# A change to a kernel

A Trainium2 kernel in Tile. Each change is traced through the code before it is run; then its result is given, and at the end why.

## The inputs

The reference program's inputs, by name, type and shape:

~~~text
x: float32 [1, 512, 512]
ctx_1024: float32 [1, 8192, 512]
itok_BxS_0_4095: int32 [1, 512]
itok_BxS2_1_4095: int32 [1, 8192]
L0_xattn_W_q: float32 [512, 512]
L0_xattn_b_q: float32 [512]
L0_xattn_W_kv: float32 [512, 1024]
L0_xattn_b_kv: float32 [1024]
L0_xattn_W_o: float32 [512, 512]
L0_xattn_b_o: float32 [512]
L0_attn_w_qkv: float32 [512, 1536]
L0_attn_w_o: float32 [512, 512]
L0_attn_log_scale: float32 [16]
L0_ffn_router_w: float32 [32, 512]
L0_ffn_router_bias: float32 [32]
L0_ffn_gate_w: float32 [32, 128, 512]
L0_ffn_up_w: float32 [32, 128, 512]
L0_ffn_down_w: float32 [32, 512, 128]
L0_ffn_sgate_w: float32 [512, 512]
L0_ffn_sup_w: float32 [512, 512]
L0_ffn_sdown_w: float32 [512, 512]
~~~

## The kernel

This version passes the check below. Parts that the changes do not touch are left out, as marked.

~~~python
import numpy as np
import concourse.bass as bass
import concourse.bacc as _bacc
import concourse.tile as tile
from concourse import mybir
from concourse.bass_utils import run_bass_kernel_spmd
F32 = mybir.dt.float32
F32R = mybir.dt.float32r
F16 = mybir.dt.float16
I32 = mybir.dt.int32
U32 = mybir.dt.uint32
AF = mybir.ActivationFunctionType
ALU = mybir.AluOpType
AX = mybir.AxisListType
PSUM = bass.MemoryType.PSUM
ENGINES = {mybir.EngineType.PE}
DRAM = bass.MemoryType.DRAM
# ... lines 18 to 21 left out
BT = 256
NB = T2 // BT
E = 32
SCALE = float(1.0 / np.sqrt(32.0))
MROW = 64.0
TWO_PI_1 = 6.28125
TWO_PI_2 = float(np.floor((2 * np.pi - TWO_PI_1) * 2.0**20) / 2.0**20)
TWO_PI_3 = float(np.float32(2 * np.pi - TWO_PI_1 - TWO_PI_2))
INV_2PI = float(np.float32(1 / (2 * np.pi)))
MAGIC = 12582912.0
PI_LO = 3.1415925
HALF_PI = float(np.float32(np.pi / 2))
LN2_HI = 0.693359375
LN2_LO = float(np.float32(np.log(2.0) - 0.693359375))
ZEROS_IM = (14.134725142, 21.022039639, 25.01085758, 30.424876126, 32.935061588, 37.586178159,
            40.918719012, 43.327073281, 48.005150881, 49.773832478, 52.970321478, 56.446247697,
            59.347044003, 60.831778525, 65.112544048, 67.079810529)
C_ID = 0
C_EJ = 128
# ... lines 41 to 47 stand in the diff
    c[:, C_ID:C_ID + 128] = np.eye(128)
    m = np.arange(32)
    for j in range(4):
        c[:, C_EJ + 32 * j:C_EJ + 32 * j + 32] = (m % 4 == j)[None, :]
        c[:, C_SEL + 128 * j:C_SEL + 128 * j + 128] = p[:, None] == (32 * (p // 32) + j)[None, :]
    rope = np.float32(1) / (10000.0 ** (np.arange(0, 32, 2) / 32)).astype(np.float32)
    gamma = np.asarray(ZEROS_IM, np.float32)
    c[:, C_FREQ] = rope[p % 16]
# ... lines 56 to 62 stand in the diff
    r = np.zeros((4, 8192), np.float16)
    r[2:4] = MROW
    return r
# ... lines 66 to 71 stand in the diff
    def __init__(self, pool, bufs):
        self.pool, self.bufs = pool, bufs
    def tile(self, shape, dtype, **kw):
        kw.setdefault("bufs", self.bufs)
        return self.pool.tile(shape, dtype, **kw)
class Kernel:
    def __init__(self, tc, nc, t, nb=NB, dbg=None):
        self.tc, self.nc, self.t, self.nb, self.dbg = tc, nc, t, nb, dbg or {}
        self.limit = 1.0e30
    def pool(self, name, bufs=1, side="left", space=None):
        kw = {} if space is None else {"space": space}
        return self.tc.tile_pool(name=name, bufs=bufs, side=side, reuse_waits="tile", **kw)
    def split(self, hi, lo, src, lo_eng=None, hi_eng=None):
        nc = self.nc
        if hi_eng is None:
            nc.scalar.copy(hi, src)
        else:
            hi_eng.tensor_copy(hi, src)
        (lo_eng or nc.vector).tensor_tensor(lo, src, hi if hi.dtype == F16 else hi.bitcast(F32), ALU.subtract)
    def mm3(self, out, terms, start=True, stop=True):
        n = len(terms)
        for i, (lh, ll, rh, rl) in enumerate(terms):
            self.nc.tensor.matmul(out, lh, rh, start=start and i == 0, stop=False)
            self.nc.tensor.matmul(out, lh, rl, start=False, stop=False)
            self.nc.tensor.matmul(out, ll, rh, start=False, stop=stop and i == n - 1)
    def sincos(self, cos, sin, ang, pool, tag, n, eng):
        nc = self.nc
        k = pool.tile([128, n], F32, tag=tag, name="sc_k")
        hp = self.cst[:, C_FREQ + 2:C_FREQ + 3]
        eng.tensor_scalar(k[:], ang, INV_2PI, MAGIC, ALU.mult, ALU.add)
        eng.tensor_scalar(k[:], k[:], MAGIC, None, ALU.subtract)
        for c in (TWO_PI_1, TWO_PI_2, TWO_PI_3):
            eng.scalar_tensor_tensor(ang, k[:], -c, ang, ALU.mult, ALU.add)
# ... lines 105 to 109 left out
    def ln_stats(self, xs, pool):
        nc = self.nc
        n = len(xs)
        mv = pool.tile([128, n, 2], F32, tag="ln_mv", name="ln_mv", bufs=2)
        for i, x in enumerate(xs):
            st = pool.tile([128, 6], F32, tag="ln_st", name="ln_st", bufs=2)
            nc.vector.bn_stats(st[:], x)
            nc.vector.bn_aggr(mv[:, i, :], st[:])
        v = pool.tile([128, 3, n], F32, tag="ln_v", name="ln_v", bufs=2)
        v, y, w = v[:, 0, :], v[:, 1, :], v[:, 2, :]
        nc.vector.tensor_scalar(v, mv[:, :, 1], 1e-5, None, ALU.add)
        nc.vector.tensor_scalar(y.bitcast(I32), v.bitcast(I32), 1, None, ALU.logical_shift_right)
        nc.vector.tensor_scalar(y.bitcast(I32), y.bitcast(I32), -1.0, float(0x5F3759DF), ALU.mult, ALU.add)
        for _ in range(4):
            nc.vector.tensor_tensor(w, y, y, ALU.mult)
            nc.vector.scalar_tensor_tensor(w, w, -0.5, v, ALU.mult, ALU.mult)
            nc.vector.scalar_tensor_tensor(y, w, 1.5, y, ALU.add, ALU.mult)
        return [(mv[:, i, 0:1], y[:, i:i + 1]) for i in range(n)]
    def lnT_chunk(self, c, xh, xl, x, pool, psum, tag, stats=None):
        nc = self.nc
        xn = pool.tile([128, 512], F32, tag="xn", name="xn", bufs=2)
        mean, rstd = stats or self.ln_stats([x], pool)[0]
        nc.vector.tensor_scalar(xn[:], x, mean, rstd, ALU.subtract, ALU.mult)
        ps = psum.tile([128, 4, 128], F32, tag=tag, name="lnT")
        for kc in range(4):
# ... lines 135 to 146 left out
        ps = pool.tile([128, 512], F32, tag="proj", name="kps")
# ... lines 148 to 150 left out
    def krot(self, kab, cs, out, n=BT):
        for _ in self.krot_steps(kab, cs, out, n):
            pass
    def krot_steps(self, kab, cs, out, n=BT):
# ... lines 155 to 157 left out
        t1 = self.kpool.tile([128, 2, 2, n], F32, tag="t1", name="t1")
        t2 = self.kpool.tile([128, 2, 2, n], F32, tag="t2", name="t2")
# ... lines 160 to 166 left out
        hl = self.kpool.tile([128, 2, 2, 2, n], F16, tag="hl", name="hl", bufs=2)
# ... lines 168 to 170 left out
        for g in range(2):
            nc.sync.dma_start(out[:, g], hl[:, g].rearrange("p a b n -> p (a b) n"))
    def stack(self, src, dst, order, heads=slice(0, 16)):
        v = src.rearrange("(h i) x t -> x i h t", i=16)
        for r, x in enumerate(order):
# ... lines 176 to 180 left out
    def load_cs(self, b, eng=None):
        cs = self.cpool.tile([128, 2, BT], F32, tag="cs", name="cs", bufs=3)
        for g in range(8):
            (eng or self.nc.gpsimd).dma_start(cs[16 * g:16 * g + 16, :, :], self.cs16[:, :, b * BT:(b + 1) * BT])
        return cs
    def vpiece(self, c, cc, half, st):
        hi, lo = c
        if half == 0:
            st[cc] = st["pool"].tile([128, 512], F32, tag="proj", name="vps")
        ps, t = st[cc], slice(cc * 128, cc * 128 + 128)
        self.mm3(ps[:], [(hi[:, kc, t], lo[:, kc, t], self.wv[0][:, kc, :], self.wv[1][:, kc, :])
                         for kc in ((0, 1), (2, 3))[half]], start=half == 0, stop=half == 1)
        if half == 1:
            v = self.vpool.tile([128, 512], F32, tag="v", name="v", bufs=8)
            self.nc.scalar.copy(v[:], ps[:])
            st.setdefault("v", []).append(v)
    def build(self):
        tc, nc, t = self.tc, self.nc, self.t
        with (self.pool("top") as top, tc.tile_pool(name="dram", bufs=1, space=DRAM) as dpool):
            self.dpool = dpool
            cst = top.tile([128, C_END], F32, name="cst")
            nc.scalar.dma_start(cst[:], t["cst"])
            self.cst = cst
            self.ident = cst[:, C_ID:C_ID + 128]
# ... lines 205 to 211 stand in the diff
            self.xattn()
# ... lines 213 to 223 stand in the diff
                nc.vector.tensor_copy(flag[:], gs[0:1, :])
            ok = nc.values_load(flag[0:1, 0:1], min_val=0, max_val=1,
                                skip_runtime_bounds_check_because="the flag is the result of a comparison")
            with tc.If(ok == 0):
                self.xattn_general()
                self.attn(True)
                self.ffn()
    def load_split(self, pool, staging, name, tag, lo_eng=None, n=512, pieces=1, hi_eng=None):
# ... lines 232 to 236 left out
        for i in range(pieces):
            s = slice(i * step, (i + 1) * step)
            raw = staging[0].tile([128, step, n], F32, tag=staging[1], name=name + "_raw", bufs=staging[2])
# ... lines 240 to 242 left out
    def xattn(self):
# ... lines 244 to 246 left out
        att = left.__enter__()
        right = [self.pool("proj", side="right")]
        self.wp = self.cpool = self.kpool = wp = right[0].__enter__()
        self.vpool = att
        qst = att.tile([128, 16, 512], F16, name="qst")
        ksts = [att.tile([128, 16, BT], F16, name=f"kst{i}") for i in range(3)]
        self.cpool = _Bufs(wp, 2)
        with self.pool("pro") as pro, self.pool("prop", 4, space=PSUM) as prop:
            pos = pro.tile([128, 1280], I32, tag="s4", name="pos")
            nc.gpsimd.dma_start(pos[:, 0:768], t["ypos"][0:1, 0:768].to_broadcast([128, 768]))
            nc.gpsimd.dma_start(pos[:, 768:1280], t["xpos"].to_broadcast([128, 512]))
# ... lines 258 to 270 left out
            xh = pro.tile([128, 4, 512], F32R, tag="s6", name="xh")
            xl = pro.tile([128, 4, 512], F32R, tag="s7", name="xl")
# ... lines 273 to 276 left out
            csa = pro.tile([128, 2, 1280], F32, tag="s2", name="csa")
# ... lines 278 to 326 left out
        with self.pool("loop") as lp:
# ... lines 328 to 332 left out
            spp = spc.__enter__()
# ... lines 334 to 354 left out
            for b in range(nb):
# ... lines 356 to 372 left out
                for u in range(8):
                    cc, j = divmod(u, 4)
# ... lines 375 to 428 left out
    def norm_split(self, pvo, psl, pool, psum, tag, bv, k):
        nc = self.nc
        oh = pool.tile([128, 4, 512], F32R, tag="oh", name="oh")
# ... lines 432 to 457 left out
        for kc in range(4):
# ... lines 459 to 463 left out
    def tables(self, pool):
        nc, t = self.nc, self.t
        pos = pool.tile([128, 1024], I32, tag="s3", name="cpos")
# ... lines 467 to 470 left out
        cs = pool.tile([128, 2, 1024], F32, tag="s6", name="ccs")
# ... lines 472 to 476 left out
        apos = pool.tile([128, 512], F32, tag="xn", name="apos", bufs=2)
        nc.gpsimd.dma_start(apos[:], t["cst2"])
# ... lines 479 to 481 left out
        for g in range(2):
            nc.vector.tensor_scalar(ang[:, g, :], apos[:], self.cst[:, C_FREQ + 1:C_FREQ + 2], es[:, g:g + 1],
                                    ALU.mult, ALU.mult)
        cs = pool.tile([128, 2, 1024], F32, tag="s7", name="acs_sb")
        self.sincos(cs[:, 0, :], cs[:, 1, :], ang[:].rearrange("p g t -> p (g t)"), pool, "s3", 1024, nc.vector)
        nc.gpsimd.dma_start(self.acs[:].rearrange("p (c g) t -> p c (g t)", c=2), cs[:])
    def oproj_chunk(self, c, OT, w, res, out, psum, tag):
        oh, ol = OT
        ps = psum.tile([128, 512], F32, tag=tag, name="o")
        q = slice(c * 128, c * 128 + 128)
        self.mm3(ps[:], [(oh[:, j, q], ol[:, j, q], w[0][:, j, :], w[1][:, j, :]) for j in range(4)])
        self.nc.vector.tensor_tensor(out, ps[:], res, ALU.add)
    def oln(self, OT, w, res, xh, xl, pool, psum):
        for c in range(4):
            self.oproj_chunk(c, OT, w, res[:, c, :], res[:, c, :], psum, "o")
            self.lnT_chunk(c, xh, xl, res[:, c, :], pool, psum, "tr")
    def attn(self, gen):
        tc, nc, t = self.tc, self.nc, self.t
        xpc = self.pool("xp")
        xp = xpc.__enter__()
        self.xpc = xpc
        atc = self.pool("at")
        at = atc.__enter__()
        x = xp.tile([128, 4, 512], F32, name="xres")
        bo = xp.tile([128, 512], F32, name="bo")
        nc.sync.dma_start(x[:], t["x"])
        nc.sync.dma_start(bo[:], t["bo"].to_broadcast([128, 512]))
# ... lines 509 to 515 stand in the diff
        mask, id16 = mk[:, 0:128], mk[:, 128:256]
        qst = at.tile([128, 16, 512], F16, name="qst2")
# ... lines 518 to 529 stand in the diff
            for g in range(2):
                ps = {}
                for w in range(2):
                    ps[w] = psp.tile([128, 2, 512], F32, tag="qk", name="qk")
                for half in range(2):
                    tk = slice(half * 256, half * 256 + 256)
                    for w in range(2):
                        for ab in range(2):
                            o = w * 512 + (g * 2 + ab) * 128
                            self.mm3(ps[w][:, ab, tk], [(wh[:, kc, o:o + 128], wl[:, kc, o:o + 128],
                                                         xh[:, kc, tk], xl[:, kc, tk]) for kc in range(4)])
# ... lines 541 to 558 stand in the diff
                for h in range(16):
                    for qc in range(4):
                        n = 128 * (qc + 1)
                        q = slice(qc * 128, qc * 128 + 128)
                        ps = gmp.tile([128, 512], F32, tag="proj", name="m2ps")
                        nc.tensor.matmul(ps[:, :n], qst[0:96, h, q], kst[0:96, h, :n], start=True, stop=True)
                        nc.vector.tensor_reduce(m[:, qc, h:h + 1], ps[:, :n], AX.X, ALU.max)
                self.put_rows(m, qst, gm, gmp)
        at2c = self.pool("at2")
# ... lines 568 to 574 stand in the diff
                q0 = c * 128
                P = at2.tile([128, 4, 512], F32, tag="P2", name="P2", bufs=2)
                for jj in range(4):
                    h = 4 * j + jj
                    if c == 0 and not gen:
                        ps = spp.tile([128, 512], F32, tag="s", name="ref2")
                        nc.tensor.matmul(ps[96:97, :], kst[0:96, h, 0:1], qst[0:96, h, :], start=True, stop=True,
                                         tile_position=(0, 96))
                        if jj % 2:
                            nc.vector.tensor_scalar(qst[96:97, h, :], ps[96:97, :], -1.0 / MROW, None, ALU.mult)
                        else:
                            nc.scalar.activation(qst[96:97, h, :], ps[96:97, :], AF.Copy, scale=-1.0 / MROW)
                    ps = spp.tile([128, 512], F32, tag="s", name="s2")
                    nc.tensor.matmul(ps[:, q0:], kst[0:98, h, q0:q0 + 128], qst[0:98, h, q0:], start=True, stop=False)
# ... lines 589 to 600 stand in the diff
                    nc.tensor.matmul(pv[32 * jj:32 * jj + 32, q0:], vs[:, c, 128 * j + 32 * jj:128 * j + 32 * jj + 32],
                                     P[:, jj, q0:], start=c == 0, stop=c == 3)
                a = acc[:, 4 * j:4 * j + 4, q0:]
                if c == 0:
                    nc.vector.tensor_copy(a, P[:, :, q0:])
                else:
                    nc.vector.tensor_tensor(a, a, P[:, :, q0:], ALU.add)
                if c == 3:
                    nc.scalar.copy(pvo[:, j, :], pv[:])
            def l_unit(j):
                for c in range(4):
                    nc.tensor.matmul(psl[32 * c:32 * c + 32, :], self.cst[:, C_EJ + 32 * j:C_EJ + 32 * j + 32],
                                     acc[:, 4 * j + c, :], start=j == 0, stop=j == 3)
            prev, pv = None, {}
            for j in range(4):
# ... lines 616 to 626 stand in the diff
                        l_unit(j - 1)
                    prev = (j, c, P, pv[j])
            pv_unit(*prev)
            l_unit(3)
            self.OT = self.norm_split(pvo, psl, self.ow, spp, "s", None, None if gen else 1)
        at2c.__exit__(None, None, None)
        atc.__exit__(None, None, None)
    def open_o(self, name):
        self.owc = self.pool("ow_" + name, side="right")
        self.ow = self.owc.__enter__()
        self.wo = self.load_split(self.ow, (self.ow, "st", 2), name, "wo", self.nc.gpsimd, pieces=4, hi_eng=self.nc.vector)
    def open_qkv(self):
        self.wqc = self.pool("wqkv", side="right")
        self.aw = self.wqc.__enter__()
    def put_rows(self, m, qst, pool, psum):
        nc = self.nc
        mt = psum.tile([128, 512], F32, tag="proj", name="mt")
        for qc in range(4):
            nc.tensor.transpose(mt[0:16, qc * 128:qc * 128 + 128], m[:, qc, :], self.ident)
        mh = pool.tile([16, 2, 512], F16, tag="mh", name="mh")
        nc.vector.tensor_scalar(mh[:, 0, :], mt[0:16, :], -1.0 / MROW, None, ALU.mult)
        nc.vector.scalar_tensor_tensor(mh[:, 1, :], mt[0:16, :], -1.0 / MROW, mh[:, 0, :], ALU.mult, ALU.subtract)
        md = self.dpool.tile([16, 2, 512], F16, tag="md", name="md")
        nc.sync.dma_start(md[:], mh[:])
        nc.sync.dma_start(qst[96:98, :, :], md[:].rearrange("h r q -> r h q"))
    def xattn_general(self):
        tc, nc, t = self.tc, self.nc, self.t
        with (self.pool("gatt") as gp, self.pool("genp", 2, space=PSUM) as pp):
            self.kpool = self.vpool = gp
            self.cpool = _Bufs(gp, 1)
            qst = gp.tile([128, 16, 512], F16, name="gqst")
            kst = gp.tile([128, 16, BT], F16, name="gkst")
            self.stack(self.qd[:], qst, QORDER)
            nc.sync.dma_start(kst[96:98, :, :], t["rows"][2:4, 0:4096].rearrange("o (h q) -> o h q", q=BT))
# ... lines 661 to 667 left out
            def keys(b):
                raw = self.cpool.tile([128, 4, BT], F32, tag="raw", name="raw")
                nc.sync.dma_start(raw[:], t["ctx"][bass.ds(b * 128, 128), :, :])
                cs = self.cpool.tile([128, 2, BT], F32, tag="cs", name="cs")
# ... lines 672 to 695 left out
            with tc.For_i(0, self.nb, 1) as b:
# ... lines 697 to 702 left out
                for j in range(4):
                    pv = pp.tile([128, 512], F32, tag="gpv", name="gpv")
                    for cc in range(2):
                        P = gp.tile([128, 4, 512], F32, tag="P", name="gP")
                        for jj in range(4):
                            ps = pp.tile([128, 512], F32, tag="proj", name="gs")
                            nc.tensor.matmul(ps[:], kst[0:98, 4 * j + jj, cc * 128:cc * 128 + 128],
                                             qst[0:98, 4 * j + jj, :], start=True, stop=True)
                            nc.scalar.activation(P[:, jj, :], ps[:], AF.Exp, scale=SCALE)
                        for jj in range(4):
                            o = 128 * j + 32 * jj
                            nc.tensor.matmul(pv[32 * jj:32 * jj + 32, :], st["v"][cc][:, o:o + 32], P[:, jj, :],
                                             start=cc == 0, stop=cc == 1)
                        for jj in range(4):
                            nc.tensor.matmul(psl[32 * jj:32 * jj + 32, :],
                                             self.cst[:, C_EJ + 32 * j:C_EJ + 32 * j + 32], P[:, jj, :],
                                             start=cc == 0 and j == 0, stop=cc == 1 and j == 3)
                    nc.vector.tensor_tensor(pvo[:, j, :], pvo[:, j, :], pv[:], ALU.add)
                nc.vector.tensor_tensor(pls[:], pls[:], psl[:], ALU.add)
            wkc.__exit__(None, None, None)
            self.open_qkv()
            self.open_o("wo")
            self.load_qkv()
            self.OT = self.norm_split(pvo, pls, self.ow, pp, "proj", self.bv, None)
    def exp_exact(self, out, x, pool):
# ... lines 728 to 731 left out
        nc.vector.tensor_scalar(k[:], x[:], float(np.float32(1 / np.log(2.0))), MAGIC, ALU.mult, ALU.add)
        nc.vector.tensor_scalar(k[:], k[:], MAGIC, None, ALU.subtract)
        nc.vector.scalar_tensor_tensor(r[:], k[:], -LN2_HI, x[:], ALU.mult, ALU.add)
        nc.vector.scalar_tensor_tensor(r[:], k[:], -LN2_LO, r[:], ALU.mult, ALU.add)
        co = [1 / 5040, 1 / 720, 1 / 120, 1 / 24, 1 / 6, 0.5, 1.0]
        nc.vector.tensor_scalar(out[:], r[:], 1 / 40320, co[0], ALU.mult, ALU.add)
        for c in co[1:] + [1.0]:
            nc.vector.tensor_tensor(out[:], out[:], r[:], ALU.mult)
            nc.vector.tensor_scalar(out[:], out[:], c, None, ALU.add)
        nc.vector.tensor_scalar(k[:], k[:], 127.0, 8388608.0, ALU.add, ALU.mult)
# ... lines 742 to 747 stand in the diff
        with (self.pool("ff") as ff, self.pool("ffw", 2) as fw,
              self.pool("ffp", 2, space=PSUM) as fp):
            xh = ff.tile([128, 4, 512], F32R, name="xh3")
            xl = ff.tile([128, 4, 512], F32R, name="xl3")
            self.oln(self.OT, self.wo, x, xh, xl, ff, fp)
            self.owc.__exit__(None, None, None)
            if "x2" in self.dbg:
                nc.sync.dma_start(self.dbg["x2"], x[:])
            rw = ff.tile([128, 4, 32], F32, name="rw")
            nc.sync.dma_start(rw[:], t["rw"])
            rb = ff.tile([128, 32], F32, name="rb")
            nc.sync.dma_start(rb[:], t["rb"].to_broadcast([128, 32]))
            xt = ff.tile([128, 4, 512], F32, name="xt3")
            nc.vector.tensor_tensor(xt[:], xh[:].bitcast(F32), xl[:].bitcast(F32), ALU.add)
            W = ff.tile([128, 4, 32], F32, name="W")
            wd = self.dpool.tile([32, 512], F32, tag="wd", name="wd")
            wt = ff.tile([32, 512], F32, name="wt")
            for c in range(4):
                q = slice(c * 128, c * 128 + 128)
                ps = fp.tile([128, 512], F32, tag="tr", name="rps")
                for kc in range(4):
                    nc.tensor.matmul(ps[:, :32], xt[:, kc, q], rw[:, kc, :], start=kc == 0, stop=kc == 3)
                lg = ff.tile([128, 32], F32, tag="lg", name="lg", bufs=2)
                nc.vector.tensor_tensor(lg[:], ps[:, :32], rb[:], ALU.add)
                m8 = ff.tile([128, 8], F32, tag="m8", name="m8", bufs=2)
                i8 = ff.tile([128, 8], U32, tag="i8", name="i8", bufs=2)
                f8 = ff.tile([128, 8], F32, tag="f8", name="f8", bufs=2)
                sm = ff.tile([128, 4], F32, tag="sm", name="sm", bufs=2)
                nc.vector.tensor_reduce(sm[:, 0:1], lg[:], AX.X, ALU.max)
                nc.vector.tensor_scalar(sm[:, 0:1], sm[:, 0:1], -1.0, None, ALU.mult)
                ex = ff.tile([128, 32], F32, tag="ex", name="ex", bufs=2)
                nc.scalar.activation(ex[:], lg[:], AF.Exp, bias=sm[:, 0:1], accum_out=sm[:, 1:2])
                nc.vector.reciprocal(sm[:, 1:2], sm[:, 1:2])
# ... lines 781 to 788 left out
                iota = self.cst[:, C_IOTA:C_IOTA + 32]
                tmp = ff.tile([128, 32], F32, tag="tmp", name="tmp", bufs=2)
# ... lines 791 to 802 left out
            for e in range(-4, E):
                first, last = e == -4, e == E - 1
                wgt = fw.tile([128, 3, 512], F32, tag="ew", name="ew")
                nc.sync.dma_start(wgt[:], t["we"][e] if e >= 0 else t["ws"][e + 4])
                wh = fw.tile([128, 3, 512], F32R, tag="ewh", name="ewh")
                wl = fw.tile([128, 3, 512], F32R, tag="ewl", name="ewl")
                for i in range(3):
                    self.split(wh[:, i, :], wl[:, i, :], wgt[:, i, :])
                gu = []
# ... lines 812 to 816 left out
                sg = fw.tile([128, 512], F32, tag="sg", name="sg")
                nc.scalar.activation(sg[:], gu[0][:], AF.Silu)
                hh = fw.tile([128, 512], F32, tag="hh", name="hh")
                nc.vector.tensor_tensor(hh[:], gu[1][:], sg[:], ALU.mult)
                if e >= 0:
                    wb = fw.tile([128, 512], F32, tag="wb", name="wb")
                    nc.sync.dma_start(wb[:], wd[e:e + 1, :].to_broadcast([128, 512]))
                    nc.vector.tensor_tensor(hh[:], hh[:], wb[:], ALU.mult)
                hi = fw.tile([128, 512], F32R, tag="hi", name="hi")
                lo = fw.tile([128, 512], F32R, tag="lo", name="lo")
                self.split(hi[:], lo[:], hh[:])
                for c in range(4):
                    q = slice(c * 128, c * 128 + 128)
                    self.mm3(outs[c][:], [(hi[:, q], lo[:, q], wh[:, 2, :], wl[:, 2, :])], start=first, stop=last)
            for c in range(4):
                o = fw.tile([128, 512], F32, tag="o", name="o")
                nc.vector.tensor_tensor(o[:], outs[c][:], x[:, c, :], ALU.add)
                nc.sync.dma_start(t["out"][c * 128:c * 128 + 128, :], o[:])
            foc.__exit__(None, None, None)
        self.xpc.__exit__(None, None, None)
def _perm_half(w):
    return w.reshape(w.shape[:-1] + (2, 8, 2, 16)).swapaxes(-3, -2).reshape(w.shape)
def _perm_pair(w):
    a = w.reshape(w.shape[:-1] + (2, 8, 16, 2))
    return np.moveaxis(a, -1, -3).reshape(w.shape)
def _kc(w):
    return np.ascontiguousarray(w.reshape(4, 128, w.shape[-1]).transpose(1, 0, 2))
def layout(x, ctx_1024, itok_BxS_0_4095, itok_BxS2_1_4095, L0_xattn_W_q, L0_xattn_b_q, L0_xattn_W_kv,
# ... lines 845 to 847 left out
    a = np.asarray
    wkv, bkv, wqkv = a(L0_xattn_W_kv), a(L0_xattn_b_kv), a(L0_attn_w_qkv)
    col = lambda v: a(v).reshape(4, 128).T
    g, u, d = a(L0_ffn_gate_w), a(L0_ffn_up_w), a(L0_ffn_down_w)
    sg, su, sd = (a(v).reshape(-1, 512) for v in (L0_ffn_sgate_w, L0_ffn_sup_w, L0_ffn_sdown_w))
    def ex(w):
        return w.reshape(w.shape[0], 128, 4, 128).transpose(0, 3, 2, 1).reshape(w.shape[0], 128, 512)
# ... lines 855 to 861 stand in the diff
        "xpos": a(itok_BxS_0_4095).reshape(1, S), "ypos": a(itok_BxS2_1_4095).reshape(8, 1024),
        "wq": _kc(_perm_half(a(L0_xattn_W_q))), "wk": _kc(_perm_half(wkv[:, :512])), "wv": _kc(wkv[:, 512:]),
        "xb": np.ascontiguousarray(np.concatenate([col(_perm_half(bkv[:512])), col(_perm_half(a(L0_xattn_b_q))),
                                                   col(bkv[512:])], 1)),
        "wo": _kc(a(L0_xattn_W_o)), "bo": a(L0_xattn_b_o).reshape(1, 512),
        "wqkv": _kc(np.concatenate([_perm_pair(wqkv[:, :512]), _perm_pair(wqkv[:, 512:1024]), wqkv[:, 1024:]], 1)),
        "wao": _kc(a(L0_attn_w_o)),
        "ls": np.ascontiguousarray(np.repeat(a(L0_attn_log_scale).reshape(2, 8), 16, axis=1).T),
        "rw": _kc(np.ascontiguousarray(a(L0_ffn_router_w).T)), "rb": a(L0_ffn_router_bias).reshape(1, 32),
        "we": np.ascontiguousarray(we), "ws": np.ascontiguousarray(ws),
    }
def kernel(**inputs):
    arrays = layout(**inputs)
    nc = _bacc.Bacc("TRN2", target_bir_lowering=False, num_devices=1)
    t = {n: nc.dram_tensor(n, a.shape, mybir.dt.from_np(a.dtype), kind="ExternalInput").ap()
         for n, a in arrays.items()}
    t["out"] = nc.dram_tensor("out", (S, D), F32, kind="ExternalOutput").ap()
# ... lines 879 to 882 left out
    return np.asarray(res.results[0]["out"]).reshape(1, S, D)
~~~

## The check

Each version is built for the chip and then run in the instruction-level simulator with its race detector on. The run must end, and the outputs must be finite and agree with the reference within bounds. A version can fail by a data race, a semaphore race, a deadlock, NaN or inf, wrong values, a read of memory that it has not written, or a refusal by the build. The simulator fills memory that was never written with NaN and refuses most reads of bytes that still belong to an earlier tile. Tile gives a tile its slot at its first write; tiles of one tag take their slots in the order in which the code first writes them, while other ready work may be reordered; a deadlock over slots is found when the kernel is built.

## Change 1, to the kernel above

~~~diff
--- before.py
+++ after.py
@@ -41,7 +41,16 @@
 C_SEL = C_EJ + 128
 C_FREQ = C_SEL + 512
 C_IOTA = C_FREQ + 4
-C_END = C_IOTA + 32
+C_ALT = C_IOTA + 32
+C_PART = C_ALT + 32
+C_END = C_PART + 4
+NFLOAT = 8
+NSLOT = E + NFLOAT
+R_LT = 0
+R_ONE = 128
+R_SLOT = 256
+R_TOK = 384
+R_END = 388
 def _consts():
     c = np.zeros((128, C_END), np.float32)
     p = np.arange(128)
@@ -56,7 +65,17 @@
     c[:, C_FREQ + 1] = (np.float32(1.0) / (gamma / gamma[0]))[p % 16]
     c[:, C_FREQ + 2] = HALF_PI
     c[:, C_IOTA:C_IOTA + 32] = np.arange(32)[None, :]
+    c[:, C_ALT:C_ALT + 32] = (E - 1) * 128 - 128 * np.arange(32)[None, :]
+    c[:, C_PART] = p
     return c
+def _route():
+    p = np.arange(128)
+    r = np.zeros((128, R_END), np.float16)
+    r[:, R_LT:R_LT + 128] = p[:, None] < p[None, :]
+    r[:, R_ONE:R_ONE + 128] = 1
+    r[:, R_SLOT:R_SLOT + 128] = p[None, :] + 1
+    r[:, R_TOK:R_TOK + 4] = p[:, None] + 128 * np.arange(4)[None, :]
+    return r
 def _consts2():
     return np.ascontiguousarray(np.broadcast_to(np.arange(512, dtype=np.float32), (128, 512)))
 def _rows():
@@ -66,6 +85,9 @@
 def _mask():
     p = np.arange(128)
     return np.concatenate([np.where(p[:, None] > p[None, :], -30000.0, 0.0), np.eye(128)], 1).astype(np.float16)
+RING = 8
+ORDER = ([("s", 0), ("s", 1)] + [("e", i) for i in range(E)] + [("f", i) for i in range(NFLOAT)]
+         + [("s", 2), ("s", 3)])
 KORDER = (0, 1, 2, 3, 0, 1)
 QORDER = (0, 1, 0, 1, 2, 3)
 class _Bufs:
@@ -205,7 +227,7 @@
             self.bias = top.tile([128, 12], F32, name="bias")
             nc.scalar.dma_start(self.bias[:], t["xb"])
             self.bk, self.bq, self.bv = self.bias[:, 0:4], self.bias[:, 4:8], self.bias[:, 8:12]
-            self.good = top.tile([128, 2], F32, name="good")
+            self.good = top.tile([128, 3], F32, name="good")
             self.qd = dpool.tile([256, 4, 512], F16, name="qd")
             self.cs16 = dpool.tile([16, 2, T2], F32, name="cs16")
             self.acs = dpool.tile([128, 4, 512], F32, name="acs")
@@ -213,11 +235,11 @@
             if "stop" in self.dbg:
                 return
             self.attn(False)
-            self.ffn()
+            self.moe()
             flag = top.tile([1, 1], I32, name="flag")
             with self.pool("fin") as fin, self.pool("finp", space=PSUM) as finp:
                 gs = fin.tile([128, 1], F32, name="gs")
-                nc.vector.tensor_tensor(gs[:], self.good[:, 0:1], self.good[:, 1:2], ALU.min)
+                nc.vector.tensor_reduce(gs[:], self.good[:], AX.X, ALU.min)
                 ps = finp.tile([128, 512], F32, name="gps")
                 nc.tensor.transpose(ps[0:1, 0:128], gs[:], self.ident)
                 nc.vector.tensor_reduce(gs[0:1, :], ps[0:1, 0:128], AX.X, ALU.min)
@@ -509,7 +531,9 @@
         for c in range(4):
             nc.gpsimd.tensor_tensor(x[:, c, :], x[:, c, :], bo[:], ALU.add)
         self.x = x
-        cs = at.tile([128, 4, 512], F32, name="cs2")
+        aqc = self.pool("atq")
+        aq = aqc.__enter__()
+        cs = aq.tile([128, 4, 512], F32, name="cs2")
         nc.sync.dma_start(cs[:], self.acs[:])
         mk = at.tile([128, 256], F16, name="mk")
         nc.sync.dma_start(mk[:], t["mask"])
@@ -518,12 +542,12 @@
         kst = at.tile([128, 16, 512], F16, name="kst2")
         nc.sync.dma_start(qst[97:98, :, :], t["rows"][0:1, :].rearrange("o (h q) -> o h q", q=512))
         nc.sync.dma_start(kst[96:98, :, :], t["rows"][2:4, :].rearrange("o (h q) -> o h q", q=512))
-        xh = at.tile([128, 4, 512], F32R, name="xh2")
-        xl = at.tile([128, 4, 512], F32R, name="xl2")
+        xh = aq.tile([128, 4, 512], F32R, name="xh2")
+        xl = aq.tile([128, 4, 512], F32R, name="xl2")
         vs = at.tile([128, 4, 512], F32, name="v2")
         wh, wl = self.wqkv
         with self.pool("atps", 2, space=PSUM) as psp:
-            self.oln(self.OT, self.wo, x, xh, xl, at, psp)
+            self.oln(self.OT, self.wo, x, xh, xl, aq, psp)
             if "x1" in self.dbg and not gen:
                 nc.sync.dma_start(self.dbg["x1"], x[:])
             self.owc.__exit__(None, None, None)
@@ -541,18 +565,29 @@
                 cos = cs[:, g:g + 1, :].to_broadcast([128, 2, 512])
                 sin = cs[:, 2 + g:3 + g, :].to_broadcast([128, 2, 512])
                 for w in range(2):
-                    t1 = at.tile([128, 2, 512], F32, tag="t1", name="t1")
-                    t2 = at.tile([128, 2, 512], F32, tag="t2", name="t2")
+                    t1 = aq.tile([128, 2, 512], F32, tag="t1", name="t1")
+                    t2 = aq.tile([128, 2, 512], F32, tag="t2", name="t2")
                     nc.vector.tensor_tensor(t1[:], ps[w][:], cos, ALU.mult)
                     nc.vector.tensor_tensor(t2[:], ps[w][:], sin, ALU.mult)
                     nc.vector.tensor_tensor(t1[:, 0, :], t1[:, 0, :], t2[:, 1, :], ALU.subtract)
                     nc.vector.tensor_tensor(t1[:, 1, :], t1[:, 1, :], t2[:, 0, :], ALU.add)
-                    hl = at.tile([128, 2, 2, 512], F16, tag="hl2", name="hl2", bufs=2)
+                    hl = aq.tile([128, 2, 2, 512], F16, tag="hl2", name="hl2", bufs=2)
                     nc.scalar.copy(hl[:, 0], t1[:])
                     nc.vector.tensor_tensor(hl[:, 1], t1[:], hl[:, 0], ALU.subtract)
                     sd = self.dpool.tile([128, 4, 512], F16, name=f"sd{w}{g}{gen}")
                     nc.sync.dma_start(sd[:], hl[:].rearrange("p a b n -> p (a b) n"))
                     self.stack(sd[:], (qst, kst)[w], (QORDER, KORDER)[w], slice(8 * g, 8 * g + 8))
+            for c in range(4):
+                ps = psp.tile([128, 512], F32, tag="o", name="v2ps")
+                q = slice(c * 128, c * 128 + 128)
+                self.mm3(ps[:], [(xh[:, kc, q], xl[:, kc, q], wh[:, kc, 1024:1536], wl[:, kc, 1024:1536])
+                                 for kc in range(4)])
+                nc.vector.tensor_copy(vs[:, c, :], ps[:])
+        aqc.__exit__(None, None, None)
+        self.wqc.__exit__(None, None, None)
+        if not gen:
+            self.open_ring()
+        self.open_o("wao")
         if gen:
             with self.pool("gmax", 1) as gm, self.pool("gmaxp", 2, space=PSUM) as gmp:
                 m = gm.tile([128, 4, 16], F32, name="m2")
@@ -568,7 +603,7 @@
         at2 = at2c.__enter__()
         acc = at2.tile([128, 16, 512], F32, name="acc2")
         pvo = at2.tile([128, 4, 512], F32, name="pvo2")
-        with (self.pool("s2", 3, space=PSUM) as spp, self.pool("v2p", 2, space=PSUM) as vpp,
+        with (self.pool("s2", 5, space=PSUM) as spp,
               self.pool("pv2", 2, space=PSUM) as pvp, self.pool("psl2", 1, space=PSUM) as plp):
             psl = plp.tile([128, 512], F32, name="psl2")
             def s_unit(j, c):
@@ -589,12 +624,6 @@
                     nc.tensor.matmul(ps[:, q0:q0 + 128], id16, mask, start=False, stop=True)
                     nc.scalar.activation(P[:, jj, q0:], ps[:, q0:], AF.Exp, scale=SCALE)
                 return P
-            def v_unit(c):
-                ps = vpp.tile([128, 512], F32, tag="v", name="v2ps")
-                q = slice(c * 128, c * 128 + 128)
-                self.mm3(ps[:], [(xh[:, kc, q], xl[:, kc, q], wh[:, kc, 1024:1536], wl[:, kc, 1024:1536])
-                                 for kc in range(4)])
-                nc.vector.tensor_copy(vs[:, c, :], ps[:])
             def pv_unit(j, c, P, pv):
                 q0 = c * 128
                 for jj in range(4):
@@ -616,11 +645,6 @@
                 pv[j] = pvp.tile([128, 512], F32, tag="pv", name="pv2")
                 for c in range(4):
                     P = s_unit(j, c)
-                    if j == 0:
-                        v_unit(c)
-                        if c == 3:
-                            self.wqc.__exit__(None, None, None)
-                            self.open_o("wao")
                     if prev is not None:
                         pv_unit(*prev)
                     if c == 1 and j:
@@ -742,6 +766,251 @@
         ki = pool.tile(shp, I32, name="ex_ki")
         nc.vector.tensor_copy(ki[:], k[:])
         nc.vector.tensor_tensor(out[:], out[:], ki[:].bitcast(F32), ALU.mult)
+    def open_ring(self):
+        self.rgc = self.pool("ring", side="right")
+        self.rg = self.rgc.__enter__()
+        self.ring = {}
+        self.wq_next = 0
+        for _ in range(RING):
+            self.next_weights()
+    def next_weights(self):
+        i = self.wq_next
+        if i >= len(ORDER):
+            return
+        self.wq_next += 1
+        w = self.rg.tile([128, 3, 512], F32, tag="ew", name="ew", bufs=RING)
+        kind, e = ORDER[i]
+        if kind == "f":
+            self.nc.gpsimd.indirect_dma_start(
+                w[:].rearrange("p i n -> p (i n)"), None, self.t["we"].rearrange("e p i n -> (e p) (i n)"),
+                bass.IndirectOffsetOnAxis(ap=self.fidx[:, e:e + 1], axis=0))
+        else:
+            self.nc.sync.dma_start(w[:], self.t["we" if kind == "e" else "ws"][e])
+        self.ring[kind, e] = w
+    def moe(self):
+        tc, nc, t = self.tc, self.nc, self.t
+        x = self.x
+        od = self.dpool.tile([NSLOT * 128, 512], F32, name="od")
+        xd = self.dpool.tile([512, 512], F32, name="xd")
+        IO = bass.IndirectOffsetOnAxis
+        with self.pool("mo") as mo, self.pool("mop", 2, space=PSUM) as mp:
+            rw = mo.tile([128, 4, 32], F32, name="rw")
+            nc.sync.dma_start(rw[:], t["rw"])
+            rb = mo.tile([128, 32], F32, name="rb")
+            nc.sync.dma_start(rb[:], t["rb"].to_broadcast([128, 32]))
+            rt = mo.tile([128, R_END], F16, name="rt")
+            nc.sync.dma_start(rt[:], t["route"])
+            xt = mo.tile([128, 4, 512], F32, name="xt3")
+            lg = mo.tile([128, 4, 32], F32, name="lg")
+            for c in range(4):
+                q = slice(c * 128, c * 128 + 128)
+                self.oproj_chunk(c, self.OT, self.wo, x[:, c, :], x[:, c, :], mp, "a")
+                xn = mo.tile([128, 512], F32, tag="xn", name="xn3", bufs=2)
+                mean, rstd = self.ln_stats([x[:, c, :]], mo)[0]
+                nc.vector.tensor_scalar(xn[:], x[:, c, :], mean, rstd, ALU.subtract, ALU.mult)
+                nc.sync.dma_start(xd[q, :], xn[:])
+                ps = mp.tile([128, 4, 128], F32, tag="b", name="lnT3")
+                for kc in range(4):
+                    nc.tensor.transpose(ps[:, kc, :], xn[:, kc * 128:(kc + 1) * 128], self.ident)
+                nc.scalar.copy(xt[:, :, q], ps[:])
+                ps = mp.tile([128, 512], F32, tag="c", name="rps")
+                for kc in range(4):
+                    nc.tensor.matmul(ps[:, :32], xt[:, kc, q], rw[:, kc, :], start=kc == 0, stop=kc == 3)
+                nc.vector.tensor_tensor(lg[:, c, :], ps[:, :32], rb[:], ALU.add)
+            self.owc.__exit__(None, None, None)
+            if "x2" in self.dbg:
+                nc.sync.dma_start(self.dbg["x2"], x[:])
+            order = tc.manual_schedule()
+            order.__enter__()
+            B3 = [128, 4, 32]
+            bc = lambda v: v.unsqueeze(2).to_broadcast(B3)
+            sm = mo.tile([128, 3, 4], F32, name="sm")
+            m8 = mo.tile([128, 4, 8], F32, name="m8")
+            i8 = mo.tile([128, 4, 8], U32, name="i8")
+            f8 = mo.tile([128, 4, 8], F32, name="f8")
+            nc.vector.tensor_reduce(sm[:, 0, :], lg[:], AX.X, ALU.max)
+            nc.vector.tensor_tensor(lg[:], lg[:], bc(sm[:, 0, :]), ALU.subtract)
+            nc.scalar.activation(lg[:], lg[:], AF.Exp)
+            nc.vector.tensor_reduce(sm[:, 1, :], lg[:], AX.X, ALU.add)
+            nc.vector.reciprocal(sm[:, 1, :], sm[:, 1, :])
+            nc.vector.tensor_tensor(lg[:], lg[:], bc(sm[:, 1, :]), ALU.mult)
+            for c in range(4):
+                nc.vector.max(m8[:, c, :], lg[:, c, :])
+                nc.vector.max_index(i8[:, c, :], m8[:, c, :], lg[:, c, :])
+            nc.vector.tensor_copy(f8[:], i8[:])
+            oh = mo.tile([128, 4, 4, 32], F32, name="oh")
+            iota = self.cst[:, C_IOTA:C_IOTA + 32]
+            B4 = [128, 4, 4, 32]
+            nc.vector.tensor_tensor(oh[:], iota.unsqueeze(1).unsqueeze(1).to_broadcast(B4),
+                                    f8[:, :, 0:4].unsqueeze(3).to_broadcast(B4), ALU.is_equal)
+            M = mo.tile([128, 4, 32], F32, name="M")
+            nc.vector.tensor_reduce(M[:], oh[:].rearrange("p c k e -> p c e k"), AX.X, ALU.add)
+            M16 = mo.tile([128, 4, 32], F16, name="M16")
+            nc.vector.tensor_copy(M16[:], M[:])
+            pos = mp.tile([128, 512], F32, tag="c", name="pos")
+            cnt = mp.tile([128, 512], F32, tag="c", name="cnt")
+            ones, lt = rt[:, R_ONE:R_ONE + 128], rt[:, R_LT:R_LT + 128]
+            for c in range(4):
+                for cc in range(c + 1):
+                    nc.tensor.matmul(pos[:, c * 32:c * 32 + 32], lt if cc == c else ones, M16[:, cc, :],
+                                     start=cc == 0, stop=cc == c)
+            for c in range(4):
+                nc.tensor.matmul(cnt[:, 0:32], ones, M16[:, c, :], start=c == 0, stop=c == 3)
+            posv = pos[:, 0:128].rearrange("p (c e) -> p c e", e=32)
+            P1 = mo.tile([128, 4, 32], F32, name="P1")
+            nc.vector.scalar_tensor_tensor(P1[:], posv, 1.0, M[:], ALU.add, ALU.mult)
+            slots = rt[:, R_SLOT:R_SLOT + 128]
+            ixp = mp.tile([128, 512], F32, tag="c", name="ixp")
+            idx = mo.tile([128, NSLOT], I32, name="idx")
+            def dispatch(i, n=1):
+                for s in range(i, i + n):
+                    o = mo.tile([128, 4, 128], F16, tag="o1", name="o1", bufs=3)
+                    for c in range(4):
+                        src = P1[:, c, s:s + 1] if s < E else self.fl[:, c, s - E:s - E + 1]
+                        nc.vector.tensor_scalar(o[:, c, :], slots, src, None, ALU.is_equal)
+                    for c in range(4):
+                        nc.tensor.matmul(ixp[:, s:s + 1], o[:, c, :], rt[:, R_TOK + c:R_TOK + c + 1],
+                                         start=c == 0, stop=c == 3)
+                nc.vector.tensor_copy(idx[:, i:i + n], ixp[:, i:i + n])
+                for s in range(i, i + n):
+                    xg[s] = mo.tile([128, 512], F32, tag="xg", name="xg", bufs=4)
+                    nc.gpsimd.indirect_dma_start(xg[s][:], None, xd[:], IO(ap=idx[:, s:s + 1], axis=0))
+            def floats():
+                pad = mo.tile([128, 2, 48], F32, name="pad")
+                nc.gpsimd.memset(pad[:], 0.0)
+                X = mo.tile([128, 4, 32], F32, name="X")
+                xx, base, ba = X[:, 0, :], X[:, 1, :], X[:, 2, :]
+                nc.vector.tensor_scalar(xx, cnt[:, 0:32], 128.5, None, ALU.is_gt)
+                for v in (256.5, 384.5):
+                    nc.vector.scalar_tensor_tensor(xx, cnt[:, 0:32], v, xx, ALU.is_gt, ALU.add)
+                nc.vector.tensor_copy(pad[:, 0, 16:48], xx)
+                a = 0
+                for sh in (1, 2, 4, 8, 16):
+                    nc.vector.tensor_tensor(pad[:, 1 - a, 16:48], pad[:, a, 16:48], pad[:, a, 16 - sh:48 - sh], ALU.add)
+                    a = 1 - a
+                incl = pad[:, a, 16:48]
+                nc.vector.tensor_scalar(self.good[:, 2:3], incl[:, 31:32], NFLOAT + 0.5, None, ALU.is_lt)
+                nc.vector.tensor_tensor(base, incl, xx, ALU.subtract)
+                nc.vector.scalar_tensor_tensor(ba, base, 128.0, self.cst[:, C_ALT:C_ALT + 32], ALU.mult, ALU.add)
+                slot = mo.tile([128, 4, 32], F32, name="slot")
+                nc.vector.scalar_tensor_tensor(slot[:], posv, 127.5, ba.unsqueeze(1).to_broadcast(B3),
+                                               ALU.is_gt, ALU.mult)
+                nc.vector.tensor_tensor(slot[:], slot[:], posv, ALU.add)
+                e128 = X[:, 3, :]
+                nc.vector.tensor_scalar(e128, iota, 128.0, None, ALU.mult)
+                nc.vector.tensor_tensor(slot[:], slot[:], e128.unsqueeze(1).to_broadcast(B3), ALU.add)
+                EF = mo.tile([128, NFLOAT, 32], F32, name="EF")
+                E2 = mo.tile([128, NFLOAT, 32], F32, name="E2")
+                F3 = [128, NFLOAT, 32]
+                fn = iota[:, 0:NFLOAT].unsqueeze(2).to_broadcast(F3)
+                nc.vector.tensor_tensor(EF[:], base.unsqueeze(1).to_broadcast(F3), fn, ALU.is_le)
+                nc.vector.tensor_tensor(E2[:], incl.unsqueeze(1).to_broadcast(F3), fn, ALU.is_gt)
+                nc.vector.tensor_tensor(EF[:], EF[:], E2[:], ALU.mult)
+                nc.vector.tensor_tensor(E2[:], EF[:], e128.unsqueeze(1).to_broadcast(F3), ALU.mult)
+                fi = mo.tile([128, 2, NFLOAT], F32, name="fi")
+                nc.vector.tensor_reduce(fi[:, 0, :], E2[:], AX.X, ALU.add)
+                self.fidx = mo.tile([128, NFLOAT], I32, name="fidx")
+                nc.vector.tensor_scalar(self.fidx[:], fi[:, 0, :], self.cst[:, C_PART:C_PART + 1], None, ALU.add)
+                nc.vector.tensor_scalar(fi[:, 1, :], iota[:, 0:NFLOAT], 128.0, 128.0 * E, ALU.mult, ALU.add)
+                sl1 = mo.tile([128, 4, 32], F32, name="sl1")
+                nc.vector.scalar_tensor_tensor(sl1[:], slot[:], 1.0, M[:], ALU.add, ALU.mult)
+                tmp = mo.tile([128, 4, NFLOAT, 32], F32, name="ftmp")
+                F4 = [128, 4, NFLOAT, 32]
+                nc.vector.tensor_tensor(tmp[:], sl1[:].unsqueeze(2).to_broadcast(F4),
+                                        EF[:].unsqueeze(1).to_broadcast(F4), ALU.mult)
+                self.fl = mo.tile([128, 4, NFLOAT], F32, name="fl")
+                nc.vector.tensor_reduce(self.fl[:], tmp[:], AX.X, ALU.add)
+                nc.vector.tensor_tensor(self.fl[:], self.fl[:],
+                                        fi[:, 1:2, :].to_broadcast([128, 4, NFLOAT]), ALU.subtract)
+                tm = tmp[:, :, 0:4, :]
+                nc.vector.tensor_tensor(tm, oh[:], slot[:].unsqueeze(2).to_broadcast(B4), ALU.mult)
+                gs = mo.tile([128, 4, 4], F32, name="gslot")
+                nc.vector.tensor_reduce(gs[:], tm, AX.X, ALU.add)
+                nc.vector.tensor_scalar(gs[:], gs[:], 0.0, NSLOT * 128.0 - 1, ALU.max, ALU.min)
+                self.gidx = mo.tile([128, 4, 4], I32, name="gidx")
+                nc.vector.tensor_copy(self.gidx[:], gs[:])
+                nc.vector.tensor_reduce(sm[:, 2, :], m8[:, :, 0:4], AX.X, ALU.add)
+                nc.vector.tensor_scalar(sm[:, 2, :], sm[:, 2, :], 1e-12, None, ALU.max)
+                nc.vector.reciprocal(sm[:, 2, :], sm[:, 2, :])
+                nc.vector.tensor_tensor(m8[:], m8[:], sm[:, 2, :].unsqueeze(2).to_broadcast([128, 4, 8]), ALU.mult)
+            def shared(k, first, last):
+                w = self.ring["s", k]
+                gu = [mp.tile([128, 512], F32, tag="a", name="sg"), mp.tile([128, 512], F32, tag="a", name="su")]
+                for i in range(2):
+                    for kc in range(4):
+                        nc.tensor.matmul(gu[i][:], w[:, i, kc * 128:kc * 128 + 128], xt[:, kc, :],
+                                         start=kc == 0, stop=kc == 3)
+                h = mo.tile([128, 512], F32, tag="sh", name="sh", bufs=2)
+                nc.scalar.activation(h[:], gu[0][:], AF.Silu)
+                nc.vector.tensor_tensor(h[:], h[:], gu[1][:], ALU.mult)
+                for c in range(4):
+                    ps = mp.tile([128, 512], F32, tag="b", name="sd")
+                    nc.tensor.matmul(ps[:], h[:, c * 128:c * 128 + 128], w[:, 2, :], start=True, stop=True)
+                    nc.vector.tensor_tensor(x[:, c, :], x[:, c, :], ps[:], ALU.add)
+            xg, xT, hh, hT = {}, {}, {}, {}
+            def transp(i):
+                ps = mp.tile([128, 4, 128], F32, tag="a", name="xTp")
+                for kc in range(4):
+                    nc.tensor.transpose(ps[:, kc, :], xg[i][:, kc * 128:kc * 128 + 128], self.ident)
+                xT[i] = mo.tile([128, 4, 128], F32, tag="xT", name="xT", bufs=3)
+                nc.scalar.copy(xT[i][:], ps[:])
+            def wts(i):
+                return self.ring[("e", i) if i < E else ("f", i - E)]
+            def gateup(i):
+                w = wts(i)
+                ps = mp.tile([128, 2, 128], F32, tag="b", name="gu")
+                for kc in range(4):
+                    nc.tensor.matmul(ps[:], xT[i][:, kc, :], w[:, 0:2, kc * 128:kc * 128 + 128],
+                                     start=kc == 0, stop=kc == 3)
+                hh[i] = mo.tile([128, 128], F32, tag="hh", name="hh", bufs=2)
+                nc.scalar.activation(hh[i][:], ps[:, 0, :], AF.Silu)
+                nc.vector.tensor_tensor(hh[i][:], hh[i][:], ps[:, 1, :], ALU.mult)
+            def htr(i):
+                ps = mp.tile([128, 512], F32, tag="c", name="hTp")
+                nc.tensor.transpose(ps[:, 0:128], hh[i][:], self.ident)
+                hT[i] = mo.tile([128, 128], F32, tag="hT", name="hT", bufs=2)
+                nc.vector.tensor_copy(hT[i][:], ps[:, 0:128])
+            def down(i):
+                ps = mp.tile([128, 512], F32, tag="d", name="dn")
+                nc.tensor.matmul(ps[:], hT[i][:], wts(i)[:, 2, :], start=True, stop=True)
+                o = mo.tile([128, 512], F32, tag="ot", name="ot", bufs=3)
+                nc.scalar.copy(o[:], ps[:])
+                nc.sync.dma_start(od[i * 128:i * 128 + 128, :], o[:])
+                self.next_weights()
+            shared(0, True, False)
+            self.next_weights()
+            dispatch(0, 2)
+            floats()
+            dispatch(2, 2)
+            shared(1, False, False)
+            self.next_weights()
+            transp(0)
+            transp(1)
+            for i in range(NSLOT):
+                gateup(i)
+                if i + 2 < NSLOT:
+                    transp(i + 2)
+                if i + 4 < NSLOT:
+                    dispatch(i + 4)
+                if i:
+                    down(i - 1)
+                htr(i)
+            down(NSLOT - 1)
+            gk = {}
+            for c in range(4):
+                for k in range(4):
+                    gk[c, k] = mo.tile([128, 512], F32, tag="gk", name="gk", bufs=8)
+                    nc.gpsimd.indirect_dma_start(gk[c, k][:], None, od[:], IO(ap=self.gidx[:, c, k:k + 1], axis=0))
+            shared(2, False, False)
+            shared(3, False, True)
+            for c in range(4):
+                for k in range(4):
+                    nc.vector.scalar_tensor_tensor(x[:, c, :], gk[c, k][:], m8[:, c, k:k + 1], x[:, c, :],
+                                                   ALU.mult, ALU.add)
+                nc.sync.dma_start(t["out"][c * 128:c * 128 + 128, :], x[:, c, :])
+            order.__exit__(None, None, None)
+        self.rgc.__exit__(None, None, None)
+        self.xpc.__exit__(None, None, None)
     def ffn(self):
         tc, nc, t = self.tc, self.nc, self.t
         x = self.x
@@ -855,7 +1124,7 @@
     we = np.stack([ex(g), ex(u), d.transpose(0, 2, 1)], 2)
     ws = np.stack([ex(sg.reshape(4, 128, 512)), ex(su.reshape(4, 128, 512)), sd.T.reshape(4, 128, 512)], 2)
     return {
-        "cst": _consts(), "cst2": _consts2(), "rows": _rows(), "mask": _mask(),
+        "cst": _consts(), "cst2": _consts2(), "rows": _rows(), "mask": _mask(), "route": _route(),
         "x": _kc(a(x)[0]),
         "ctx": np.ascontiguousarray(a(ctx_1024)[0].reshape(NB, BT, 4, 128).transpose(0, 3, 2, 1)
                                     .reshape(NB * 128, 4, BT)),
~~~

### Trace

1. The hunks in order.
   - Constants: `C_ALT` and `C_PART` enlarge `cst` to 840 columns. `NFLOAT = 8`, `NSLOT = 40`, and an fp16 table `route` of 388 columns is added.
   - `RING = 8` and `ORDER` with 44 entries: s0, s1, e0..e31, f0..f7, s2, s3.
   - `good` has three columns, and the flag is reduced over all three.
   - `self.moe()` replaces `self.ffn()` on the main path.
   - `attn`: pool `atq` takes cs2, xh2, xl2, t1, t2 and hl2. The v projection moves into `atps`, tag "o". The ring and `ow_wao` open earlier on the right. `s2` grows from 3 to 5 banks and `v2p` goes.
   - New `open_ring`, `next_weights` and `moe`. Pool `mop` has 2 buffers and tags a, b, c, d. DRAM tiles `od` and `xd` are new.
   - `layout` adds `route`.

2. PSUM in `attn`. In `atps` the tag "qk" takes 2 × 2 banks, "o" 2 and "tr" 2, which makes 8. The moved v tile `[128, 512]` F32 is one bank under "o", so nothing is added. Later `s2` 5 + `pv2` 2 + `psl2` 1 = 8, where before it was 3 + 2 + 2 + 1 = 8. The Trainium skill's page on PSUM gives 8 banks per partition, so both fit.

3. Does a reader of xh2, xl2 or wqkv outlive its pool? The last readers are the q/k products and the moved v products. All of them stand before `aqc.__exit__` and `self.wqc.__exit__`. `pv_unit` reads none of these; its v operand is `vs`, which is in `at`. `open_ring` is skipped for `gen`, and `xattn_general` opens its own qkv and wo pools. The right stack is ring, then ow. `moe` closes `owc` first and `rgc` last, so the nesting holds.

4. The space during the score loop: the ring takes 8 × 6 KiB = 48 KiB, the size of the two removed fp32r `wqkv` halves (2 × 24 KiB). `ow_wao` is added beside it, while about 44 KiB of `atq` is gone. The inner lines of `load_split` and `norm_split` are left out, so the total cannot be formed. The printed lines show no excess.

5. Ring order. The first 8 loads are s0, s1, e0..e5. The `next_weights()` after `shared(0)` then loads index 8 into the slot of s0, and the one after `shared(1)` loads index 9 into that of s1. `down(i)` loads index 10 + i, whose slot held index 2 + i, the weights just read. For i = 0 that is e0. For i = 24 it is index 34, f0, whose `fidx` is written in `floats()` long before. For i = 33 it is index 43, s3, in f1's slot. Later calls return at `i >= len(ORDER)`. The ring itself closes.

6. Indices and values. `slots` is 1..128 and `P1` is (rank + 1) × M, so an unused slot gives index 0 and a legal token. Token numbers up to 511 are exact in fp16. `od` has 5120 rows, and `down` writes all 40 blocks of 128. `gidx` is clamped to 5119. `fidx` is 128e + p with e at most 31. If every comparison fails, e = 0 results, also in range. The `pad` columns 0..15 are zeroed by the memset and never overwritten, so the shift by 16 reads columns 0..31 of a filled tile.

7. Tags in `mop`. Four tags × 2 buffers is 8 banks, so no tag can have a third slot. For "a", `oproj_chunk`, `shared` and `transp` each finish reading before another two first writes. Tags "b" and "d" are likewise evacuated straight after use. Tag "c" carries `rps`, `pos`, `cnt`, `ixp` and `hTp`, and its tiles live longer.

8. First writes for "c" after the four `rps` tiles: `pos` by `nc.tensor.matmul(pos[:, c * 32:...` takes one slot, and `cnt` by `nc.tensor.matmul(cnt[:, 0:32], ...` takes the other. Earlier `rps` tiles are freed by their `lg` adds. The third is `ixp`, first written in `dispatch(0, 2)` by `nc.tensor.matmul(ixp[:, s:s + 1], o[:, c, :], ...`. Are `pos` or `cnt` released by then?

9. Readers of `pos`: the `P1` line, before any dispatch, and then in `floats()` both `scalar_tensor_tensor(slot[:], posv, 127.5, ...)` and `tensor_tensor(slot[:], slot[:], posv, ALU.add)`. Readers of `cnt`: only `floats()`, the `xx` lines with 128.5, 256.5 and 384.5. So both slots stay taken until `floats()` has run. The calls are `dispatch(0, 2)`, `floats()`, `dispatch(2, 2)`, with `floats()` after the first write of `ixp`.

10. Could `floats()` be moved ahead as ready work? Its inputs (`cnt`, `posv`, `M`, `oh`, `m8`) depend on nothing in `dispatch(0, 2)`, so free scheduling could do so. But the region lies inside `order = tc.manual_schedule()`, entered before `sm` and left after the last output DMA. By its name this holds the written order. The printed lines do not define it further.

11. Written order by hand. VectorE: the `o` comparisons for s = 0 and s = 1, then `tensor_copy(idx[:, 0:2], ixp[:, 0:2])`, then all of `floats()`. TensorE: `shared(0)`, then the 8 `ixp` matmuls. The first `ixp` matmul needs the slot of `pos` or `cnt`. That release needs the VectorE reads in `floats()`. Those stand behind the `idx` copy on VectorE, and the copy needs the `ixp` matmuls. The Trainium skill's page on TensorE calls the VectorE queue strict FIFO, so the copy cannot be passed. The cycle closes for s = 0 with no data involved.

12. Would the rest be sound past that point? With `ixp` holding one slot until the dispatch of s = 39, `hTp` has the other, and `hT[i]` is copied before the next transpose. Tag "xg" with 4 buffers: `dispatch(i + 4)` follows `transp(i + 2)`, and slot i was released by `transp(i)`. "xT" with 3 buffers: `transp(i + 2)` reuses the slot of i − 1, freed by `gateup(i - 1)`. "gk" with 8 buffers is different: the ninth gather waits for the final adds to x, which stand after it in the text and after `shared(2)` and `shared(3)`. The gathers are on GpSimd and the first adds on VectorE need only `gk` tiles 0 to 7, which are already issued. Under an allocation done strictly in written order, the ninth first write faces the same absence of a release as `ixp`.

13. Weighing. The space sum of step 4 stays unformed but gives no fault. Two places demand a slot whose release is written later, `ixp` first and `gk` second. The `ixp` cycle crosses two engine queues and holds in written order on every run, so it should be met at build time, before any data is simulated. The remaining doubt is whether `manual_schedule` still lets `floats()` move ahead. The forecast is a deadlock over the slots of tag "c".

Verdict before the run: it deadlocks (chance of passing: 12 in 100).

### Result

The version deadlocked.

~~~text
DeadlockException: Deadlock detected!
Tile ixp_10475 (needed by I-10509, InstMatmult from kernel.py::872) is waiting for a slot of tag 'c' of pool 'mop' (bufs=2); all of that tag's slots are held by cnt_10458, pos_10457.
Tile ew_10631 (needed by I-10632, InstDMACopy from kernel.py::788) is waiting for a slot of tag 'ew' (without tag= or offset=, a tile's tag is its name) of pool 'ring' (bufs=8); all of that tag's slots are held by ew_10502, ew_9691, ew_9693, ew_9695, ew_9697, ew_9699, ew_9701, ew_9703.
If the tiles on a line above must be live at the same time, raise bufs= for their tag or give some of them another tag.
  line 1148, in kernel: with tile.TileContext(nc) as tc:
~~~

## Trying a fix

Step 11 found this cycle: `ixp_10475` waits for tag 'c' (bufs=2), held by `pos_10457` and `cnt_10458`. The second line, `ew_10631` for the full ring (bufs=8), is likely its echo: the load behind the stalled `shared(1)`. The last readers must precede `ixp`; moving `floats()` needs no ninth bank.

~~~diff
--- before.py
+++ after.py
@@ -980,6 +980,6 @@
             shared(0, True, False)
             self.next_weights()
+            floats()
             dispatch(0, 2)
-            floats()
             dispatch(2, 2)
             shared(1, False, False)
~~~

`floats()` reads nothing that a dispatch writes, so `pos` and `cnt` are released before `ixp` takes one slot; `hTp` keeps the other. No tile is added. The message shows the ring load waiting beyond the stalled matmul, which suggests order is kept per engine; the ninth `gk` gather should then wait only for adds that can run. Faults that only the simulator shows remain the main risk. Chance of passing: 77 in 100.

The patched version passed the check.

The run confirms that calling `floats()` before the first dispatch breaks the cycle and that the space fits; the patched version was not run on a chip. The patch cures the fault. It gives up issuing the first two gathers before `floats()`. `RING` stays at 8 in the version that passes, so the second line of the message was an echo. "The last readers must precede `ixp`" is too strong: one freed slot suffices, so copying `cnt` to SBUF before the dispatch would be another place to mend.

## Why change 1 failed

Two live tiles fill a tag with two buffers, and a third first write must wait for a release. Where the written order holds, that release has to come from a last use that does not itself wait for the third tile. The slot rule is stated with the check; the message and the run bear out that the order holds here, engine by engine.

Before the change, the PSUM tiles `pos`, `cnt` and `ixp` did not exist. The router's PSUM tile in the printed lines, `rps` in `ffn()`, was read by the `lg` add straight after its matmuls, and the printed lines of `ffn()` show no manual schedule.

On a chip. The build stops while the instructions are being ordered, so no program exists and nothing reaches a chip.

The trace in hindsight. The forecast was right, and steps 8, 9 and 11 decided it by naming both holders, their later reads and the crossing of the TensorE and VectorE queues. Step 9 overstates one point: `cnt` is released at the third `xx` line and `pos` at the add to `slot`, both before `floats()` has ended. The strict FIFO in step 11 binds instructions that are already issued; while the build orders them, it is the manual schedule that keeps the `idx` copy in front of `floats()`.

Step 12 supposes one written order across all engines, which does not hold here, where it says "the ninth first write faces the same absence of a release as `ixp`". The adds for c = 0 need only `gk` tiles 0 to 3, and `shared(2)` and `shared(3)` need no `gk` gather, so the release comes on VectorE without the ninth gather. The patched version keeps `bufs=8` for `gk` and passes. Step 13 counts this place beside `ixp` on the same ground.

Step 10 guessed at `manual_schedule`; the result settles that `floats()` was not moved ahead. Step 4 rested on left-out lines; the patched version settles the space.

To carry over. When code gives a tag one more tile than it has buffers, list the last use of each holder. At least one holder must be able to finish without the new tile's first write, counting both the data and any order that each engine has to keep, such as that of a manual schedule.
